# A change to a kernel

A Trainium2 kernel in raw Bass. Each change is traced through the code before it is run; then its result is given, and at the end why.

## The inputs

From the reference program:

~~~python
kernel_name = 'mk_hybrid_d2_jaxref_r8_7b93b3'
~~~

The reference program's inputs, by name, type and shape:

~~~text
L0_attn_a_inputs: float32 [1, 2048, 128]
L0_attn_a_ln1_scale: float32 [128]
L0_attn_a_ln1_bias: float32 [128]
L0_attn_a_wq: float32 [128, 16, 8]
L0_attn_a_wk: float32 [128, 16, 8]
L0_attn_a_wv: float32 [128, 16, 8]
L0_attn_a_wo: float32 [16, 8, 128]
L0_attn_a_ln2_scale: float32 [128]
L0_attn_a_ln2_bias: float32 [128]
L0_attn_a_w1: float32 [128, 512]
L0_attn_a_b1: float32 [512]
L0_attn_a_w2: float32 [512, 128]
L0_attn_a_b2: float32 [128]
L0_attn_b_Wq: float32 [128, 128]
L0_attn_b_Wk: float32 [128, 128]
L0_attn_b_Wv: float32 [128, 128]
L0_attn_b_Wo: float32 [128, 128]
L0_attn_b_rel: float32 [16, 129]
L0_attn_b_ln_gamma: float32 [128]
L0_attn_b_ln_beta: float32 [128]
L0_ffn_router_w: float32 [128, 16]
L0_ffn_wg_r: float32 [16, 128, 32]
L0_ffn_wu_r: float32 [16, 128, 32]
L0_ffn_wd_r: float32 [16, 32, 128]
L0_ffn_wg_s: float32 [2, 128, 64]
L0_ffn_wu_s: float32 [2, 128, 64]
L0_ffn_wd_s: float32 [2, 64, 128]
L1_attn_a_ln_gamma: float32 [128]
L1_attn_a_ln_beta: float32 [128]
L1_attn_a_w_qkv: float32 [128, 384]
L1_attn_a_w_out: float32 [128, 128]
L1_attn_a_qkscale: float32 []
L1_attn_b_W_qkv: float32 [384, 128]
L1_attn_b_W_o: float32 [128, 128]
L1_ffn_Wqkv: float32 [6, 128, 3072]
L1_ffn_q_scale: float32 [6, 64]
L1_ffn_k_scale: float32 [6, 64]
L1_ffn_Wo: float32 [6, 1024, 128]
L1_ffn_ln_g: float32 [6, 128]
L1_ffn_ln_b: float32 [6, 128]
L1_ffn_W1: float32 [6, 128, 682]
L1_ffn_b1: float32 [6, 682]
L1_ffn_W2: float32 [6, 341, 128]
L1_ffn_b2: float32 [6, 128]
~~~

## The kernel

This version passes the check below. Parts that the changes do not touch are left out, as marked.

~~~python
import itertools
from contextlib import ExitStack, contextmanager
import numpy as np
import concourse.bass as bass
from concourse import mybir
F32 = mybir.dt.float32
BF16 = mybir.dt.bfloat16
U32 = mybir.dt.uint32
ALU = mybir.AluOpType
ACT = mybir.ActivationFunctionType
AX = mybir.AxisListType
P = 128
T = 2048
NT = T // P
GW = 512
NG = T // GW
H = 16
DH = P // H
QUADS = H // 4
# ... lines 20 to 22 left out
LAYERS = 6
LH = 16
# ... lines 25 to 31 left out
PAD = WIN + 1
# ... lines 33 to 37 left out
def phase(nc, *names):
    with ExitStack() as ctx:
        sems = [ctx.enter_context(nc.semaphore(name=n, num=SEM_BASE + i)) for i, n in enumerate(names)]
        with nc.Block() as block:
            yield (block, *sems)
        nc.all_engine_barrier(sems_to_clear=range(SEM_BASE, SEM_BASE + len(names)))
def group(g):
    return slice(g * GW, (g + 1) * GW)
def load_constants(nc, pairs):
    with phase(nc, "loaded") as (block, loaded):
        @block.sync
        def _(sp):
            for dst, src in pairs:
                sp.dma_start(dst, src).then_inc(loaded, 16)
            sp.wait_ge(loaded, 16 * len(pairs))
def layer_norm(nc, c, src, dst, eps, gamma=None, beta=None, shift_from=None):
    with ExitStack() as ctx:
# ... lines 55 to 60 left out
        with phase(nc, "mean_ready", "centered", "squared", "var_ready", "log_ready", "rstd_ready",
# ... lines 62 to 65 left out
            def _(pe):
                def mean_of(g):
# ... lines 68 to 71 left out
                    pe.matmul(mean[:, g % 2, :], c.mean_w[:], src[:, group(g)],
                              start=True, stop=True).then_inc(mean_ready, 1)
                mean_of(0)
                for g in range(NG):
                    if g + 1 < NG:
# ... lines 77 to 90 left out
            def _(act):
                act.preload_act_table_set("natural_log_exp_and_others")
                for g in range(NG):
# ... lines 94 to 96 left out
                    act.activation(sq[:, g % 2, :], xc[:, group(g)], ACT.Square).then_inc(squared, 1)
                    if g >= 1:
                        rstd(act, g - 1)
                rstd(act, NG - 1)
            @block.vector
            def _(dve):
                def center(g):
# ... lines 104 to 106 left out
                    dve.tensor_tensor(xc[:, group(g)], src[:, group(g)], mean[:, g % 2, :],
                                      ALU.subtract).then_inc(centered, 1)
                if shift_from is not None:
                    for g in range(NG):
                        for rows, at in ((slice(0, HALF), PAD), (slice(HALF, P), PAD - 1)):
                            m = dve.tensor_copy(src[rows, group(g)], shift_from[rows, at + g * GW:at + (g + 1) * GW])
                        m.then_inc(taken, 1)
                center(0)
                for g in range(NG):
                    if g + 1 < NG:
# ... lines 117 to 119 left out
                    dve.tensor_tensor(dst[:, group(g)], xc[:, group(g)], rs[:, g % 2, :],
                                      ALU.mult).then_inc(normed, 1)
                    if gamma is not None:
                        dve.wait_ge(normed, g + 1)
                        dve.tensor_scalar(dst[:, group(g)], dst[:, group(g)], gamma, beta,
                                          ALU.mult, ALU.add).then_inc(scaled, 1)
def performer(nc, c, w, xn, ot):
    with ExitStack() as ctx:
        def sb(name, shape, dt=F32):
            return ctx.enter_context(on_chip(nc.sbuf_tensor, name, shape, dt))
# ... lines 130 to 144 left out
        with phase(nc, "init", "tile_in", "projected", "features", "kz_ready", "scored", "masked",
# ... lines 146 to 161 left out
            def _(pe):
                def tile(t):
# ... lines 164 to 177 left out
                    for q in range(QUADS):
# ... lines 179 to 192 left out
            def _(act):
                def tile(t):
                    act.wait_ge(attended, t + 1)
                    act.activation(ot[:, :, bass.ds(t * P, P)], o_ps[:].rearrange("p (q n) -> p q n", q=QUADS),
# ... lines 197 to 228 left out
def normalise_heads(nc, c, ot, at):
    with ExitStack() as ctx:
# ... lines 231 to 234 left out
        with phase(nc, "turned", "inverted", "divided", "back", "stored") as (
                block, turned, inverted, divided, back, stored):
            @block.tensor
            def _(pe):
                def turn(t):
                    if t >= 2:
                        pe.wait_ge(divided, t - 1)
                    for q in range(QUADS):
                        m = pe.transpose(tps[:, t % 2, q * P:(q + 1) * P], ot[:, q, t * P:(t + 1) * P], c.ident[:])
                    m.then_inc(turned, 1)
                turn(0)
                for t in range(NT):
                    if t + 1 < NT:
                        turn(t + 1)
# ... lines 249 to 266 left out
            def _(act):
                for g in range(NG):
                    act.wait_ge(back, 4 * g + 4)
                    act.activation(at[:, group(g)], aps[:, g % 2, :], ACT.Copy).then_inc(stored, 1)
def project_add(nc, w, src, dst, more):
    with ExitStack() as ctx:
        tmp = ctx.enter_context(on_chip(nc.sbuf_tensor, "pa_tmp", [P, T], F32))
        y = ctx.enter_context(on_chip(nc.psum_tensor, "pa_y", [P, NG, GW], F32))
        with phase(nc, "projected", "summed") as (block, projected, summed):
            @block.tensor
            def _(pe):
                for g in range(NG):
                    pe.matmul(y[:, g, :], w[:], src[:, group(g)], start=True, stop=True).then_inc(projected, 1)
            @block.vector
            def _(dve):
                n = 0
                for g in range(NG):
                    dve.wait_ge(projected, g + 1)
                    last = y[:, g, :]
                    for k, m in enumerate(more):
                        to = dst if k == len(more) - 1 else tmp
                        if k:
                            dve.wait_ge(summed, n)
                        dve.tensor_tensor(to[:, group(g)], last, m[:, group(g)], ALU.add).then_inc(summed, 1)
                        n += 1
                        last = to[:, group(g)]
def gelu_mlp(nc, c, w, xn, x1, x):
    with ExitStack() as ctx:
# ... lines 295 to 298 left out
        with phase(nc, "up", "gelu_done", "down", "biased", "summed") as (
                block, up, gelu_done, down, biased, summed):
            @block.tensor
            def _(pe):
                def first(g):
                    for j in range(4):
                        if g >= 1:
                            pe.wait_ge(gelu_done, 4 * g - 3 + j)
                        pe.matmul(hp[:, j, :], w.w1[:, j * P:(j + 1) * P], xn[:, group(g)],
                                  start=True, stop=True).then_inc(up, 1)
                first(0)
                for g in range(NG):
                    if g + 1 < NG:
# ... lines 312 to 320 left out
            def _(act):
                for g in range(NG):
# ... lines 323 to 329 left out
            def _(dve):
                for g in range(NG):
# ... lines 332 to 334 left out
                    dve.scalar_tensor_tensor(out=tmp[:], in0=yp[:, g % 2, :], scalar=c.v("a_b2"),
                                             in1=x1[:, group(g)], op0=ALU.add, op1=ALU.add).then_inc(biased, 1)
                    dve.wait_ge(biased, g + 1)
                    dve.tensor_tensor(x[:, group(g)], x[:, group(g)], tmp[:], ALU.add).then_inc(summed, 2)
def experts(nc, c, w, xn, x):
    with ExitStack() as ctx:
        def sb(name, shape, dt=F32):
            return ctx.enter_context(on_chip(nc.sbuf_tensor, name, shape, dt))
        comb_t = sb("moe_comb_t", [E, T])
        with ExitStack() as ctx2:
# ... lines 345 to 356 left out
            ct = ctx2.enter_context(on_chip(nc.psum_tensor, "moe_ct", [P, NG, GW], F32))
            with phase(nc, "routed", "shifted", "exps", "step", "comb_ready", "turned", "stored") as (
                    block, routed, shifted, exps, step, comb_ready, turned, stored):
# ... lines 360 to 369 left out
                def _(act):
# ... lines 371 to 373 left out
                    for g in range(NG):
                        act.activation(comb_t[:, group(g)], ct[0:E, g, :], ACT.Copy).then_inc(stored, 1)
                @block.vector
                def _(dve):
# ... lines 378 to 380 left out
                    def then(ins):
                        nonlocal n
                        n += 1
                        ins.then_inc(step, 1)
                        dve.wait_ge(step, n)
                    dve.wait_ge(routed, 1)
                    then(dve.tensor_reduce(st[:], lg[:], AX.X, ALU.max))
                    dve.tensor_tensor(pr[:], lg[:], spread(st[:, :, None]), ALU.subtract).then_inc(shifted, 1)
                    dve.wait_ge(exps, 1)
                    then(dve.tensor_reduce(st[:], pr[:], AX.X, ALU.add))
# ... lines 391 to 408 left out
        with ExitStack() as ctx3:
# ... lines 410 to 413 left out
            with phase(nc, "up_ready", "silu_done", "gated", "h_ready", "down", "summed") as (
                    block, up_ready, silu_done, gated, h_ready, down, summed):
                @block.tensor
                def _(pe):
                    def chunk(g, j):
# ... lines 419 to 423 left out
                        pe.matmul(gp[:, n % 2, :], wg, xn[:, group(g)], start=True, stop=True)
                        if j < 4:
                            pe.matmul(cp[:, n % 2, :], c.sel[:, j, :], comb_t[:, group(g)], start=True, stop=True)
                        pe.matmul(up[:, n % 2, :], wu, xn[:, group(g)], start=True, stop=True).then_inc(up_ready, 1)
# ... lines 428 to 435 left out
                    for g in range(NG):
# ... lines 437 to 440 left out
                    downs(NG - 1)
                @block.scalar
                def _(act):
                    for n in range(5 * NG):
# ... lines 445 to 448 left out
                def add_y(dve, g):
                    dve.wait_ge(down, g + 1)
                    dve.tensor_tensor(x[:, group(g)], yp[:, g % 2, :], x[:, group(g)], ALU.add).then_inc(summed, 1)
                @block.vector
                def _(dve):
                    for g in range(NG):
# ... lines 455 to 470 left out
                    add_y(dve, NG - 1)
def split_parts(nc, x, dram):
    with ExitStack() as ctx:
        parts = [ctx.enter_context(on_chip(nc.sbuf_tensor, f"sp_p{i}", [P, T], BF16)) for i in range(3)]
        rest = ctx.enter_context(on_chip(nc.sbuf_tensor, "sp_rest", [P, T], F32))
        with phase(nc, "rounded", "left", "stored") as (block, rounded, left, stored):
            @block.scalar
            def _(act):
                act.activation(parts[0][:], x[:], ACT.Copy).then_inc(rounded, 1)
                act.wait_ge(left, 1)
                act.activation(parts[1][:], rest[:], ACT.Copy).then_inc(rounded, 1)
            @block.vector
            def _(dve):
                dve.wait_ge(rounded, 1)
                dve.tensor_tensor(rest[:], x[:], parts[0][:], ALU.subtract).then_inc(left, 1)
                dve.wait_ge(left, 1)
                dve.wait_ge(rounded, 2)
                dve.tensor_tensor(parts[2][:], rest[:], parts[1][:], ALU.subtract).then_inc(left, 1)
            @block.sync
            def _(sp):
                sp.wait_ge(rounded, 1)
                sp.dma_start(dram[0], parts[0][:]).then_inc(stored, 16)
                sp.wait_ge(rounded, 2)
                sp.dma_start(dram[1], parts[1][:]).then_inc(stored, 16)
                sp.wait_ge(left, 2)
                sp.dma_start(dram[2], parts[2][:]).then_inc(stored, 16)
                sp.wait_ge(stored, 48)
def values(nc, wv, xn, v):
    with ExitStack() as ctx:
        vp = ctx.enter_context(on_chip(nc.psum_tensor, "va_ps", [P, NG, 4, P], F32))
        with phase(nc, "init", "projected", "stored") as (block, init, projected, stored):
            @block.tensor
            def _(pe):
                for t in range(NT):
                    m = pe.matmul(vp[:, t // 4, t % 4, :], xn[:, t * P:(t + 1) * P], wv[:], start=True, stop=True)
                    if t % 4 == 3:
                        m.then_inc(projected, 1)
            @block.gpsimd
            def _(pool):
                pool.memset(v[:], 1.0).then_inc(init, 1)
            @block.vector
            def _(dve):
                dve.wait_ge(init, 1)
                for g in range(NG):
                    dve.wait_ge(projected, g + 1)
                    dve.tensor_copy(v[:, 4 * g:4 * g + 4, 0:H * VW].rearrange("p t (h d) -> p t h d", h=H)[:, :, :, 0:DH],
                                    vp[:, g].rearrange("p t (h d) -> p t h d", h=H)).then_inc(stored, 1)
def near_tables(nc, c, io):
    n = 3 * P
    with ExitStack() as ctx:
        rel = ctx.enter_context(on_chip(nc.sbuf_tensor, "nt_rel", [H, 2, P + 1], F32))
        ext = ctx.enter_context(on_chip(nc.sbuf_tensor, "nt_ext", [H, 2, n], F32))
        rest = ctx.enter_context(on_chip(nc.sbuf_tensor, "nt_rest", [H, 2, n], F32))
        parts = ctx.enter_context(on_chip(nc.sbuf_tensor, "nt_parts", [H, 3, 2, n], BF16))
        with phase(nc, "loaded", "step", "stored") as (block, loaded, step, stored):
            @block.sync
            def _(sp):
                sp.dma_start(rel[:], io["rel"]).then_inc(loaded, 16)
                sp.wait_ge(step, 9)
                sp.dma_start(io["s_ext"].rearrange("a h k n -> h a k n"), parts[:]).then_inc(stored, 16)
                sp.wait_ge(stored, 16)
            @block.vector
            def _(dve):
                k = 0
                def then(ins):
                    nonlocal k
                    k += 1
                    ins.then_inc(step, 1)
                    dve.wait_ge(step, k)
                then(dve.memset(ext[:], 0.0))
                then(dve.memset(ext[:, 0, 0:P - 1], NEG))
                then(dve.memset(ext[:, 1, 2 * P:n], NEG))
                dve.wait_ge(loaded, 16)
                then(dve.tensor_scalar(ext[:, 0, P - 1:2 * P], rel[:, 0, :], rel[:, 0, P:P + 1], None, ALU.subtract))
                then(dve.tensor_scalar(ext[:, 1, P - 1:2 * P], rel[:, 1, :], rel[:, 0, P:P + 1], None, ALU.subtract))
                then(dve.tensor_copy(parts[:, 0], ext[:]))
                then(dve.tensor_tensor(rest[:], ext[:], parts[:, 0], ALU.subtract))
# ... lines 548 to 559 stand in the diff
        def sb(name, shape, dt=F32):
            return ctx.enter_context(on_chip(nc.sbuf_tensor, name, shape, dt))
        qs = sb("ca_q", [P, 2, 4, T], BF16)
# ... lines 563 to 572 stand in the diff
        a_ps = ctx.enter_context(on_chip(nc.psum_tensor, "ca_a", [P, 2, 2 * GW], F32))
# ... lines 574 to 585 stand in the diff
                pool.memset(qs[:].rearrange("p a h t -> p (a h t)").bitcast(F32), 0.0).then_inc(cleared, 1)
                pool.memset(ks[:].rearrange("p a h t -> p (a h t)").bitcast(F32), 0.0).then_inc(cleared, 1)
                pool.wait_ge(cleared, 2)
                pool.memset(ks[M_ROW:M_ROW + 3], 1.0).then_inc(cleared, 1)
            @block.sync
            def _(sp):
                def load(q):
                    for a in range(3):
                        for b in range(3):
                            r = (3 * a + b) * DH
                            for dst, src, part in ((qs, io["s_q"], a), (ks, io["s_k"], b)):
                                heads = src[part, q * 32:q * 32 + 32, :].rearrange("(h d) t -> d h t", h=4)
                                sp.dma_start(dst[r:r + DH, q % 2], heads).then_inc(loaded[q % 2], 16)
                    sp.dma_start(qs[M_ROW:M_ROW + 3, q % 2].rearrange("p h t -> p (h t)"),
                                 io["c_zero"]).then_inc(loaded[q % 2], 16)
                    if near:
                        e = io["s_ext"]
                        for h in range(4):
                            for part in range(3):
                                for k, dst in ((1, near_a), (0, near_b)):
# ... lines 606 to 625 stand in the diff
                    pe.wait_ge(loaded[q % 2], 16 * loads * (q // 2 + 1))
                def near_add(out, side, q, h, cols):
                    for k in range(n_near):
                        if near:
                            rhs = (near_a if side == "a" else near_b)[:, q % 2, h, k, cols]
                        else:
                            rhs = c.mask_a[:] if side == "a" else c.mask_b[:]
# ... lines 633 to 643 stand in the diff
                        at = a_ps[:, u % 2, lo - s * 2 * GW:hi - s * 2 * GW]
                        m = pe.matmul(at, qs[:, q % 2, h, i * P:(i + 1) * P], ks[:, q % 2, h, lo:hi],
                                      start=True, stop=True, skip_group_check=True)
                        first = max(lo, P * (i - 1 if near else i), 0)
                        if first < hi:
                            c0 = first - P * (i - 1)
# ... lines 650 to 664 stand in the diff
                    off = max(0, j - 4 * g) * P
                    pe.wait_ge(b_exp, 4 * s + 4)
                    if j == 0 and q * NG + g >= 2:
                        pe.wait_ge(o_stored, q * NG + g - 1)
                    for h in range(4):
                        m = pe.matmul(o_ps[32 * h:32 * h + 32, g % 2, off:GW],
                                      v[:, j, (4 * q + h) * VW:(4 * q + h) * VW + 32],
                                      pt[:, s % 3, h, off:GW], start=(j == 0), stop=(j == 4 * g + 3),
                                      skip_group_check=True)
                    m.then_inc(b_out, 1)
                def step_b(q, n, a_from, a_to):
                    g, j = STEPS_B[n]
                    off = max(0, j - 4 * g) * P
                    for h in range(4):
                        k = q * nb + 4 * n + h
                        if k >= 2:
                            pe.wait_ge(b_exp, k - 1)
                        m = pe.matmul(s_ps[:, k % 2, off:GW], ks[:, q % 2, h, j * P:(j + 1) * P],
                                      qs[:, q % 2, h, g * GW + off:(g + 1) * GW],
                                      start=True, stop=True, skip_group_check=True)
                        lo, hi = max(j, 4 * g), min(j + (2 if near else 1), 4 * g + 4)
                        if lo < hi:
                            m = near_add(s_ps[:, k % 2, lo * P - g * GW:hi * P - g * GW], "b", q, h,
# ... lines 688 to 713 stand in the diff
                for q in range(QUADS):
                    for n, (g, j) in enumerate(STEPS_B):
                        s = q * len(STEPS_B) + n
                        off = max(0, j - 4 * g) * P
                        if s >= 3:
                            act.wait_ge(b_out, s - 2)
                        for h in range(4):
                            k = 4 * s + h
                            act.wait_ge(b_scored, k + 1)
                            act.activation(pt[:, s % 3, h, off:GW], s_ps[:, k % 2, off:GW],
                                           ACT.Exp).then_inc(b_exp, 1)
# ... lines 725 to 773 stand in the diff
def turns_before(k):
    return 0 if isinstance(k, int) and k < 2 else (k - 2) * 10 + 4
def local_attention(nc, c, lw, xa, xb, prefetch):
    with ExitStack() as ctx:
        def sb(name, shape, dt=F32):
            return ctx.enter_context(on_chip(nc.sbuf_tensor, name, shape, dt))
        xs = sb("la_xs", [P, 2, KZ])
        raw = sb("la_raw", [P, CH, GW])
        sq = sb("la_sq", [P, 2, GW])
        tm = sb("la_tm", [P, 2, GW])
        rp = sb("la_rp", [P, 2, CH, GW])
        ss = sb("la_ss", [P, 2 * LH])
        lg = sb("la_lg", [P, 2 * LH])
        rn = sb("la_rn", [P, 2 * LH])
        qt = sb("la_qt", [P, LH // 2, P])
        kz = sb("la_kz", [P, 2, LH, KZ])
        mx = sb("la_mx", [P, LH])
        pw = sb("la_p", [P, LH, KEYS])
        pts = sb("la_pts", [KEYS, LH, P])
        vx = sb("la_vx", [KEYS, 2, 2, LH, KEYS])
        rec = sb("la_rec", [P, LH])
        otok = sb("la_otok", [P, INNER])
        ots = sb("la_ots", [P, LH // 2, P])
        proj = ctx.enter_context(on_chip(nc.psum_tensor, "la_proj", [P, 2, GW], F32))
        ring = ctx.enter_context(on_chip(nc.psum_tensor, "la_ring", [P, 2, GW], F32))
        so = ctx.enter_context(on_chip(nc.psum_tensor, "la_so", [P, 4, GW], F32))
        so_heads = so[:, :, 0:4 * KEYS].rearrange("p b (j n) -> p b j n", j=4)
        y_ps = so[:, 3, 4 * KEYS:GW]
        def heads(a):
            return a.rearrange("p (b j) n -> p b j n", b=2)
        with phase(nc, "init", "xs_ready", "projected", "raw_ready", "sq_ready",
                   "scaled_cos", "scaled_sin", "rotated", "squares_summed", "clamped", "logged",
                   "norms_ready", "normed", "turned", "q0_stored", "q1_stored", "k_even_stored",
                   "k_odd_stored", "w_stored", "o_stored",
                   "k_before", "scored", "max_ready", "shifted", "weights_ready", "values_ready",
                   "weighted", "inverted", "out_ready", "y_ready", "y_added", "scaled_tables",
                   "fetched") as (
                block, init, xs_ready, projected, raw_ready, sq_ready, scaled_cos,
                scaled_sin, rotated, squares_summed, clamped, logged, norms_ready, normed, turned,
                q0_stored, q1_stored, k_even_stored, k_odd_stored, w_stored, o_stored, k_before, scored, max_ready, shifted,
                weights_ready, values_ready, weighted, inverted, out_ready, y_ready, y_added,
                scaled_tables, fetched):
            @block.sync
            def _(sp):
                n = prefetch(sp, fetched)
                sp.wait_ge(fetched, 16 * n)
            def pipeline(eng, step):
                step(0, 0, True, False, False)
                step(1, 1, True, True, False)
                step(2, 0, True, True, True)
                step(3, 1, True, True, True)
                with eng.Fori(4, NT - 1, 2) as k:
                    step(k, 0, True, True, True)
                    step(k + 1, 1, True, True, True)
                step(NT, 0, False, True, True)
                step(NT + 1, 1, False, False, True)
            def since(k, n):
                return not isinstance(k, int) or k >= n
            @block.tensor
            def _(pe):
                def step(k, par, a, b, c_):
                    kb, pb, kc, pc = k - 1, 1 - par, k - 2, par
                    def project(i):
                        if not a:
                            return
# ... lines 839 to 881 left out
                    def score(half_heads):
# ... lines 883 to 887 left out
                        for i in (2 * half_heads, 2 * half_heads + 1):
                            pe.matmul(so[:, i, 0:4 * KEYS], c.ident_b[:], mask[:], start=True, stop=False,
# ... lines 890 to 941 left out
                    if c_:
                        if b:
                            pe.wait_ge(shifted, kb * 2 + 2)
                        pe.wait_ge(o_stored, kc * 2 + 2)
# ... lines 946 to 950 left out
                pipeline(pe, step)
            @block.scalar
            def _(act):
                def step(k, par, a, b, c_):
# ... lines 955 to 986 left out
                    def exponentials(half_heads):
# ... lines 988 to 990 left out
                        part = pw[:, 8 * half_heads:8 * half_heads + 8, :]
                        act.activation(part, part, ACT.Exp).then_inc(weights_ready, 1)
# ... lines 993 to 1015 left out
                    if c_:
                        for i in range(2):
# ... lines 1018 to 1020 left out
                            act.activation(ots[:, 4 * i:4 * i + 4, :],
                                           ring[:, i, :].rearrange("p (j n) -> p j n", j=4),
                                           ACT.Copy).then_inc(o_stored, 1)
# ... lines 1024 to 1037 left out
                pipeline(act, step)
            @block.vector
            def _(dve):
                def add_y(kc):
                    dve.wait_ge(y_ready, kc + 1)
                    at = bass.ds(kc * P + PAD, P)
                    dve.tensor_tensor(xb[:, at], y_ps, xa[:, at], ALU.add).then_inc(y_added, 1)
                def step(k, par, a, b, c_):
                    kb, pb, kc, pc = k - 1, 1 - par, k - 2, par
                    t0 = turns_before(k)
                    def rotate(i):
# ... lines 1049 to 1061 left out
                        dve.tensor_reduce(ss[:, 8 * i:8 * i + 8],
                                          sq[:, i % 2, :].rearrange("p (h d) -> p h d", h=8),
                                          AX.X, ALU.add).then_inc(squares_summed, 1)
# ... lines 1065 to 1080 left out
                    def shift(half_heads):
# ... lines 1082 to 1087 left out
                        dve.tensor_reduce(mx[:, eight].rearrange("p (b j) -> p b j", b=2), so_heads[:, banks], AX.X,
                                          ALU.max).then_inc(max_ready, 1)
                        dve.wait_ge(max_ready, n)
                        dve.tensor_tensor(heads(pw[:, eight]), so_heads[:, banks],
                                          heads(mx[:, eight, None].to_broadcast([P, 8, KEYS])),
                                          ALU.subtract).then_inc(shifted, 1)
# ... lines 1094 to 1129 left out
                pipeline(dve, step)
                add_y(NT - 1)
            @block.gpsimd
            def _(pool):
# ... lines 1134 to 1137 left out
                def step(k, par, a, b, c_):
# ... lines 1139 to 1181 left out
                pipeline(pool, step)
def local_ffn(nc, c, lw, xn, xb, xa, prefetch):
    with ExitStack() as ctx:
        def sb(name, shape):
            return ctx.enter_context(on_chip(nc.sbuf_tensor, name, shape, F32))
# ... lines 1187 to 1191 left out
        with phase(nc, "up", "gelu_done", "h_ready", "down", "added", "fetched") as (
                block, up, gelu_done, h_ready, down, added, fetched):
            @block.sync
            def _(sp):
                n = prefetch(sp, fetched)
                sp.wait_ge(fetched, 16 * n)
            @block.tensor
            def _(pe):
                def chunk(g, j):
# ... lines 1201 to 1204 left out
                    pe.matmul(gp[0:m, n % 2, :], lw.w1[:, FF + j * P:FF + j * P + m], xn[:, group(g)],
                              start=True, stop=True)
                    pe.matmul(ap[0:m, n % 2, :], lw.w1[:, j * P:j * P + m], xn[:, group(g)],
# ... lines 1208 to 1216 left out
                for g in range(NG):
# ... lines 1218 to 1221 left out
                downs(NG - 1)
            @block.scalar
            def _(act):
                for n in range(3 * NG):
# ... lines 1226 to 1232 left out
            def _(dve):
# ... lines 1234 to 1238 left out
                for g in range(NG):
# ... lines 1240 to 1249 left out
                add_y(NG - 1)
def project_qk(nc, c, kind, w, xn, qk):
    n = 2 * NG
    scale = float(1 / np.sqrt(np.float32(DH)))
    with ExitStack() as ctx:
        def sb(name, shape):
            return ctx.enter_context(on_chip(nc.sbuf_tensor, name, shape, F32))
# ... lines 1257 to 1263 left out
        with phase(nc, "projected", "step", "done", "squared", "summed", "clamped", "logged", "norm_ready") as (
                block, projected, step, done, squared, summed, clamped, logged, norm_ready):
            @block.tensor
            def _(pe):
                for u in range(n):
                    x, g = divmod(u, NG)
                    if u >= 2:
                        pe.wait_ge(done, u - 1)
                    m = pe.matmul(own[:, u % 2, :], w[:, x * P:(x + 1) * P], xn[:, group(g)], start=True, stop=True)
                    if kind != "plain":
                        m = pe.matmul(other[:, u % 2, :], w[:, (2 + x) * P:(3 + x) * P], xn[:, group(g)],
                                      start=True, stop=True)
                    m.then_inc(projected, 1)
                    if kind == "channel":
# ... lines 1278 to 1281 left out
            def _(act):
                if kind != "channel":
                    return
                act.preload_act_table_set("natural_log_exp_and_others")
                for u in range(n):
                    act.wait_ge(step, 2 * u + 2)
                    act.activation(t2[:, u % 2, :], qk[:, u // NG, group(u % NG)], ACT.Square).then_inc(squared, 1)
# ... lines 1289 to 1294 left out
            def _(dve):
                for u in range(n):
                    x, g = divmod(u, NG)
                    to = qk[:, x, group(g)]
                    dve.wait_ge(projected, u + 1)
                    if kind == "plain":
                        dve.tensor_scalar(to, own[:, u % 2, :], scale if x == 0 else 1.0, None,
                                          ALU.mult).then_inc(done, 1)
                        continue
                    if kind == "channel":
                        dve.tensor_scalar(t1[:, u % 2, :], other[:, u % 2, :], c.v("ch_sin"), None,
                                          ALU.mult).then_inc(step, 1)
                        dve.wait_ge(step, 2 * u + 1)
                        dve.scalar_tensor_tensor(out=to, in0=own[:, u % 2, :], scalar=c.v("ch_cos"),
                                                 in1=t1[:, u % 2, :], op0=ALU.mult, op1=ALU.add).then_inc(step, 1)
# ... lines 1310 to 1313 left out
                        dve.scalar_tensor_tensor(out=to, in0=to, scalar=c.qkscale[:, 0:1] if x == 0 else 1.0,
                                                 in1=t4[:, u % 2, :], op0=ALU.mult, op1=ALU.mult).then_inc(done, 1)
                        continue
                    dve.tensor_tensor(t1[:, u % 2, :], own[:, u % 2, :], c.rope_cos[:, group(g)], ALU.mult).then_inc(step, 1)
                    dve.tensor_tensor(t2[:, u % 2, :], other[:, u % 2, :], c.rope_sin[:, group(g)], ALU.mult).then_inc(step, 1)
                    dve.wait_ge(step, 3 * u + 2)
                    dve.tensor_tensor(t3[:, u % 2, :], t1[:, u % 2, :], t2[:, u % 2, :], ALU.add).then_inc(step, 1)
                    dve.wait_ge(step, 3 * u + 3)
                    dve.tensor_scalar(to, t3[:, u % 2, :], scale if x == 0 else 1.0, None, ALU.mult).then_inc(done, 1)
def add_into(nc, x, y):
    with phase(nc, "added") as (block, added):
# ... lines 1325 to 1333 left out
def build(nc, io, out, part):
    root = ExitStack()
    with root:
# ... lines 1337 to 1341 left out
        c.ident_b = keep("ident_b", [P, P], BF16)
# ... lines 1343 to 1346 left out
        def v(name, j=0):
            if name in VECTORS:
                i = VECTORS.index(name) + j
                return c.vecs[:, i:i + 1]
            i = SHAPE_VECTORS.index(name)
            return c.svecs[:, i:i + 1]
        c.v = v
        load_constants(nc, [(x[:], io["tokens"]), (c.ident[:], io["c_ident"]), (c.ident_b[:], io["c_ident_b"]), (c.flip_b[:], io["c_flip_b"]),
                            (c.mean_w[:], io["c_mean"]), (c.vecs[:], io["vecs"]), (c.svecs[:], io["c_svecs"])])
        def performer_layer():
            with ExitStack() as ctx:
# ... lines 1358 to 1362 left out
                at = keep("s1_at", [P, T], ctx=ctx)
                w.wo = keep("s1_wo", [P, P], ctx=ctx)
                with ExitStack() as ctx2:
                    ot = keep("s1_ot", [P, QUADS, T], ctx=ctx2)
# ... lines 1367 to 1375 left out
                    normalise_heads(nc, c, ot, at)
                project_add(nc, w.wo, at, u, [u])
# ... lines 1378 to 1400 left out
        def attention(kind, gamma, beta, w_qk, w_v, w_o, residual):
            with ExitStack() as ctx:
# ... lines 1403 to 1407 left out
                with ExitStack() as ctx2:
# ... lines 1409 to 1415 left out
                    loads = [(wqk[:], io[w_qk]), (wv[:], io[w_v]), (wo[:], io[w_o])]
                    if kind == "channel":
                        c.head_ones = keep("head_ones", [P, P], ctx=ctx2)
                        c.qkscale = keep("qkscale", [P, 1], ctx=ctx2)
                        loads += [(c.head_ones[:], io["c_head_ones"]),
                                  (c.qkscale[:], io["c_scale"])]
                    if kind == "position":
                        c.rope_cos = keep("rope_cos", [P, T], ctx=ctx2)
                        c.rope_sin = keep("rope_sin", [P, T], ctx=ctx2)
                        loads += [(c.rope_cos[:], io["c_rope_cos"]), (c.rope_sin[:], io["c_rope_sin"])]
                    load_constants(nc, loads)
                    project_qk(nc, c, kind, wqk, xn, qk)
# ... lines 1428 to 1430 left out
                if kind == "plain":
                    near_tables(nc, c, io)
                with ExitStack() as ctx2:
                    ot = keep("s3_ot", [P, QUADS, T], ctx=ctx2)
                    with ExitStack() as ctx3:
                        if kind != "plain":
# ... lines 1437 to 1439 left out
                        causal_attention(nc, c, io, vv, ot, kind == "plain")
                    at = keep("s3_at", [P, T], ctx=ctx2)
                    normalise_heads(nc, c, ot, at)
                    project_add(nc, wo, at, x, [x, u] if residual else [x])
        def local_layers():
            with ExitStack() as ctx:
# ... lines 1446 to 1460 left out
                def fetch(pairs):
                    def start(sp, sem):
                        for dst, src in pairs:
                            sp.dma_start(dst, src).then_inc(sem, 16)
# ... lines 1465 to 1468 left out
                with phase(nc, "copied", "cleared") as (block, copied, cleared):
                    @block.gpsimd
                    def _(pool):
                        for b in (xa, xb):
                            pool.memset(b[:, 0:PAD], 0.0).then_inc(cleared, 1)
                            pool.memset(b[:, PAD + T:], 0.0).then_inc(cleared, 1)
# ... lines 1475 to 1495 left out
        for stage in stages[part]:
            stage()
        with phase(nc, "stored") as (block, stored):
            @block.sync
            def _(sp):
                sp.dma_start(out, x[:]).then_inc(stored, 16)
                sp.wait_ge(stored, 16)
# ... lines 1503 to 1561 left out
def lay_out(a):
# ... lines 1563 to 1600 left out
    qs, ks = r["L1_ffn_q_scale"], r["L1_ffn_k_scale"]
    def swap(s):
        return np.concatenate([s[:, LD // 2:], s[:, :LD // 2]], 1)
    scales = np.stack([qs, swap(qs), ks, swap(ks)], 1).reshape(LAYERS, 1, 4 * LD)
# ... lines 1605 to 1610 left out
    for half in range(2):
        part = np.zeros((LAYERS, 3 * P), np.float32)
        part[:, :FF] = r["L1_ffn_b1"][:, half * FF:(half + 1) * FF]
        b[:, 3 * half:3 * half + 3] = part.reshape(LAYERS, 3, P)
# ... lines 1615 to 1617 left out
def program(nc, arrays, part=slice(None)):
    io = {}
    for name, a in arrays.items():
        io[name] = nc.dram_tensor(name, a.shape, mybir.dt.from_np(a.dtype), kind="ExternalInput").ap()
    io["s_q"] = nc.dram_tensor("s_q", (3, P, T), BF16, kind="Internal").ap()
    io["s_k"] = nc.dram_tensor("s_k", (3, P, T), BF16, kind="Internal").ap()
    io["s_ext"] = nc.dram_tensor("s_ext", (3, H, 2, 3 * P), BF16, kind="Internal").ap()
    out = nc.dram_tensor("out", (P, T), F32, kind="ExternalOutput").ap()
    build(nc, io, out, part)
# ... lines 1627 to 1634 left out
~~~

## The check

Each version is built for the chip and then run in the instruction-level simulator with its race detector on. The run must end, and the outputs must be finite and agree with the reference within bounds. A version can fail by a data race, a semaphore race, a deadlock, NaN or inf, wrong values, a read of memory that it has not written, or a refusal by the build. The simulator fills memory that was never written with NaN and refuses most reads of bytes that still belong to an earlier tile.

## Change 1, to the kernel above

~~~diff
--- before.py
+++ after.py
@@ -548,12 +548,30 @@
                 then(dve.tensor_copy(parts[:, 1], rest[:]))
                 then(dve.tensor_tensor(parts[:, 2], rest[:], parts[:, 1], ALU.subtract))
 M_ROW = 96
-UNITS_A = [(h, i, s) for h in range(4) for i in range(NT) for s in range(1 + (i >= 8))]
 STEPS_B = [(g, j) for g in range(NG) for j in range(4 * g + 4)]
-START_A = 4
-def units_at(step):
-    return min(len(UNITS_A), max(0, step + 1 - START_A) * len(UNITS_A) // (len(STEPS_B) - START_A - 2) + 1
-               if step >= START_A else 0)
+def scan_events():
+    events = []
+    for q in range(QUADS):
+        for g in range(NG):
+            blocks = [("block", q, g, h, i, s) for i in range(4 * g, 4 * g + 4) for h in range(4)
+                      for s in range(1 + (i >= 8))]
+            if events:
+                blocks.insert(2, ("turn",) + turn)
+            events += blocks
+            turn = (q, g)
+    return events + [("turn",) + turn]
+EVENTS = scan_events()
+def scan_schedule(lead=4, most=3):
+    steps = QUADS * len(STEPS_B)
+    done = []
+    for n in range(steps):
+        q, m = divmod(min(n + lead, steps - 1), len(STEPS_B))
+        done.append(EVENTS.index(("turn", q, STEPS_B[m][0])) + 1)
+    for n in range(steps - 2, -1, -1):
+        done[n] = max(done[n], done[n + 1] - most)
+    return done
+EVENTS_BY = scan_schedule()
+EVENTS_FIRST = EVENTS_BY[0]
 def causal_attention(nc, c, io, v, ot, near):
     n_near = 3 if near else 1
     with ExitStack() as ctx:
@@ -563,10 +581,10 @@
         ks = sb("ca_k", [P, 2, 4, T], BF16)
         pt = sb("ca_p", [P, 3, 4, GW])
         mx = sb("ca_mx", [P, 4, NT, 2])
-        negm = sb("ca_negm", [P, 4 * NT])
-        rest = sb("ca_rest", [P, 4 * NT])
-        mp = sb("ca_mp", [P, 3, 4 * NT], BF16)
-        mt = sb("ca_mt", [4 * NT, 3, P], BF16)
+        negm = sb("ca_negm", [P, 4, 4])
+        rest = sb("ca_rest", [P, 4, 4])
+        mp = sb("ca_mp", [P, 3, 4, 4], BF16)
+        mt = sb("ca_mt", [4, 2, 3, GW], BF16)
         if near:
             near_a = sb("ca_near_a", [P, 2, 4, 3, 2 * P], BF16)
             near_b = sb("ca_near_b", [P, 2, 4, 3, 2 * P], BF16)
@@ -574,12 +592,12 @@
         s_ps = ctx.enter_context(on_chip(nc.psum_tensor, "ca_s", [P, 2, GW], F32))
         o_ps = ctx.enter_context(on_chip(nc.psum_tensor, "ca_o", [P, 2, GW], F32))
         loads = 18 + 1 + (24 if near else 0)
-        with phase(nc, "cleared", "loaded_even", "loaded_odd", "a_scored", "a_reduced", "combined",
-                   "m_turned", "mt_ready", "m_placed", "b_scored", "b_exp", "b_out",
+        with phase(nc, "cleared", "loaded_even", "loaded_odd", "event_ready", "event_done", "combined",
+                   "m_placed_even", "m_placed_odd", "b_scored", "b_exp", "b_out",
                    "o_stored", "mstep", "mx_cleared") as (
-                block, cleared, loaded_even, loaded_odd, a_scored, a_reduced, combined, m_turned,
-                mt_ready, m_placed, b_scored, b_exp, b_out, o_stored, mstep, mx_cleared):
+                block, cleared, loaded_even, loaded_odd, event_ready, event_done, combined, m_placed_even, m_placed_odd, b_scored, b_exp, b_out, o_stored, mstep, mx_cleared):
             loaded = (loaded_even, loaded_odd)
+            m_placed = (m_placed_even, m_placed_odd)
             nb = 4 * len(STEPS_B)
             @block.gpsimd
             def _(pool):
@@ -606,20 +624,22 @@
                                     row = e[part, 4 * q + h, k, 0:2 * P]
                                     skew = bass.AP(row.tensor, row.offset, [[1, P], [1, 2 * P]])
                                     sp.dma_start(dst[:, q % 2, h, part, :], skew).then_inc(loaded[q % 2], 16)
-                def place(q):
-                    sp.wait_ge(mt_ready, q + 1)
+                def place(q, g):
+                    n = q * NG + g
+                    sp.wait_ge(event_done, EVENTS.index(("turn", q, g)) + 1)
+                    sp.wait_ge(loaded[q % 2], 16 * loads * (q // 2 + 1))
                     for part in range(3):
-                        sp.dma_start(qs[M_ROW + part:M_ROW + part + 1, q % 2].rearrange("o h (i n) -> o (h i) n", n=P),
-                                     mt[:, part, :]).then_inc(m_placed, 16)
+                        sp.dma_start(qs[M_ROW + part:M_ROW + part + 1, q % 2, :, group(g)],
+                                     mt[:, n % 2, part, :]).then_inc(m_placed[n % 2], 16)
                 sp.wait_ge(cleared, 3)
                 load(0)
-                load(1)
-                place(0)
-                for q in range(1, QUADS):
-                    place(q)
-                    if q + 1 < QUADS:
-                        sp.wait_ge(b_out, q * len(STEPS_B))
-                        load(q + 1)
+                for q in range(QUADS):
+                    for g in range(NG):
+                        if g == 2 and q + 1 < QUADS:
+                            if q:
+                                sp.wait_ge(b_out, q * len(STEPS_B))
+                            load(q + 1)
+                        place(q, g)
             @block.tensor
             def _(pe):
                 def wait_loaded(q):
@@ -633,11 +653,22 @@
                         m = pe.matmul(out, (c.flip_b if near else c.ident_b)[:], rhs, start=False,
                                       stop=True, skip_group_check=True)
                     return m
-                def unit_a(q, n):
-                    h, i, s = UNITS_A[n]
-                    u = q * len(UNITS_A) + n
+                def event(u):
                     if u >= 2:
-                        pe.wait_ge(a_reduced, u - 1)
+                        pe.wait_ge(event_done, u - 1)
+                    kind, q, g, *block_of = EVENTS[u]
+                    if kind == "turn":
+                        pe.wait_ge(combined, q * NG + g + 1)
+                        for part in range(3):
+                            for i in range(4):
+                                at = part * GW + i * P
+                                m = pe.transpose(a_ps[0:4, u % 2, :].bitcast(BF16)[:, at:at + P],
+                                                 mp[:, part, :, i], c.ident_b[:])
+                        m.then_inc(event_ready, 1)
+                        return
+                    h, i, s = block_of
+                    if g == 0 and h == 0 and i == 0:
+                        wait_loaded(q)
                     end = min(P * (i + 1), (s + 1) * 2 * GW)
                     for lo in range(s * 2 * GW, end, GW):
                         hi = min(lo + GW, end)
@@ -650,15 +681,7 @@
                             cols = slice(c0, c0 + hi - first)
                             out = a_ps[:, u % 2, first - s * 2 * GW:hi - s * 2 * GW]
                             m = near_add(out, "a", q, h, cols)
-                    m.then_inc(a_scored, 1)
-                def turn_m(q):
-                    u = (q + 1) * len(UNITS_A) - 1
-                    pe.wait_ge(combined, q + 1)
-                    pe.wait_ge(a_reduced, u + 1)
-                    for part in range(3):
-                        m = pe.transpose(a_ps[0:4 * NT, 0, :].bitcast(BF16)[:, part * P:(part + 1) * P],
-                                         mp[:, part, :], c.ident_b[:])
-                    m.then_inc(m_turned, 1)
+                    m.then_inc(event_ready, 1)
                 def outputs(q, n):
                     g, j = STEPS_B[n]
                     s = q * len(STEPS_B) + n
@@ -688,26 +711,20 @@
                                          slice((lo - j) * P, (hi - j) * P))
                         m.then_inc(b_scored, 1)
                         for x in range(a_from + (a_to - a_from) * h // 4, a_from + (a_to - a_from) * (h + 1) // 4):
-                            unit_a(q + 1, x)
+                            event(x)
                         if h == 1 and n:
                             outputs(q, n - 1)
                 pe.wait_ge(cleared, 3)
-                wait_loaded(0)
-                for n in range(len(UNITS_A)):
-                    unit_a(0, n)
-                turn_m(0)
+                for u in range(EVENTS_FIRST):
+                    event(u)
+                done = EVENTS_FIRST
                 for q in range(QUADS):
-                    pe.wait_ge(m_placed, 48 * (q + 1))
-                    done = 0
-                    for n in range(len(STEPS_B)):
-                        to = units_at(n) if q + 1 < QUADS else 0
-                        if to and not done:
-                            wait_loaded(q + 1)
+                    for n, (g, j) in enumerate(STEPS_B):
+                        to = EVENTS_BY[q * len(STEPS_B) + n]
+                        if j == 0:
+                            pe.wait_ge(m_placed[g % 2], 48 * ((q * NG + g) // 2 + 1))
                         step_b(q, n, done, to)
                         done = to
-                    if q + 1 < QUADS:
-                        assert done == len(UNITS_A)
-                        turn_m(q + 1)
                     outputs(q, len(STEPS_B) - 1)
             @block.scalar
             def _(act):
@@ -725,49 +742,51 @@
             @block.vector
             def _(dve):
                 dve.memset(mx[:], -3e38).then_inc(mx_cleared, 1)
-                def reduce_a(q, n):
-                    h, i, s = UNITS_A[n]
-                    u = q * len(UNITS_A) + n
+                def event(u):
+                    kind, q, g, *block_of = EVENTS[u]
+                    dve.wait_ge(event_ready, u + 1)
+                    if kind == "turn":
+                        n = q * NG + g
+                        if n >= 2:
+                            dve.wait_ge(m_placed[n % 2], 48 * (n // 2))
+                        dve.tensor_copy(mt[:, n % 2], a_ps[0:4, u % 2, :].bitcast(BF16)[:, 0:3 * GW]
+                                        .rearrange("r (a n) -> r a n", a=3)).then_inc(event_done, 1)
+                        return
+                    h, i, s = block_of
                     width = min(P * (i + 1), (s + 1) * 2 * GW) - s * 2 * GW
-                    dve.wait_ge(a_scored, u + 1)
                     if u == 0:
                         dve.wait_ge(mx_cleared, 1)
                     dve.tensor_reduce(mx[:, h, i, s:s + 1], a_ps[:, u % 2, 0:width], AX.X,
-                                      ALU.max).then_inc(a_reduced, 1)
-                def combine(q):
-                    dve.wait_ge(a_reduced, (q + 1) * len(UNITS_A))
-                    dve.tensor_reduce(negm[:], mx[:].rearrange("p h i s -> p (h i) s"), AX.X, ALU.max,
+                                      ALU.max).then_inc(event_done, 1)
+                    if i % 4 == 3 and h == 3 and s == int(i >= 8):
+                        combine(u, q, g)
+                def combine(u, q, g):
+                    n = q * NG + g
+                    dve.wait_ge(event_done, u + 1)
+                    dve.tensor_reduce(negm[:], mx[:, :, 4 * g:4 * g + 4, :], AX.X, ALU.max,
                                       negate=True).then_inc(mstep, 1)
-                    dve.wait_ge(mstep, 4 * q + 1)
-                    dve.tensor_copy(mp[:, 0, :], negm[:]).then_inc(mstep, 1)
-                    dve.wait_ge(mstep, 4 * q + 2)
-                    dve.tensor_tensor(rest[:], negm[:], mp[:, 0, :], ALU.subtract).then_inc(mstep, 1)
-                    dve.wait_ge(mstep, 4 * q + 3)
-                    dve.tensor_copy(mp[:, 1, :], rest[:]).then_inc(mstep, 1)
-                    dve.wait_ge(mstep, 4 * q + 4)
-                    dve.tensor_tensor(mp[:, 2, :], rest[:], mp[:, 1, :], ALU.subtract).then_inc(combined, 1)
-                    dve.wait_ge(m_turned, q + 1)
-                    if q:
-                        dve.wait_ge(m_placed, 48 * q)
-                    dve.tensor_copy(mt[:], a_ps[0:4 * NT, 0, :].bitcast(BF16)[:, 0:3 * P]
-                                    .rearrange("r (a n) -> r a n", a=3)).then_inc(mt_ready, 1)
+                    dve.wait_ge(mstep, 4 * n + 1)
+                    dve.tensor_copy(mp[:, 0], negm[:]).then_inc(mstep, 1)
+                    dve.wait_ge(mstep, 4 * n + 2)
+                    dve.tensor_tensor(rest[:], negm[:], mp[:, 0], ALU.subtract).then_inc(mstep, 1)
+                    dve.wait_ge(mstep, 4 * n + 3)
+                    dve.tensor_copy(mp[:, 1], rest[:]).then_inc(mstep, 1)
+                    dve.wait_ge(mstep, 4 * n + 4)
+                    dve.tensor_tensor(mp[:, 2], rest[:], mp[:, 1], ALU.subtract).then_inc(combined, 1)
                 def store_o(q, g):
                     dve.wait_ge(b_out, q * len(STEPS_B) + sum(4 * x + 4 for x in range(g + 1)))
                     dve.tensor_copy(ot[:, q, group(g)], o_ps[:, g % 2, :]).then_inc(o_stored, 1)
-                for n in range(len(UNITS_A)):
-                    reduce_a(0, n)
-                combine(0)
+                for u in range(EVENTS_FIRST):
+                    event(u)
+                done = EVENTS_FIRST
                 for q in range(QUADS):
-                    done = 0
                     for n, (g, j) in enumerate(STEPS_B):
-                        to = units_at(n) if q + 1 < QUADS else 0
+                        to = EVENTS_BY[q * len(STEPS_B) + n]
                         for x in range(done, to):
-                            reduce_a(q + 1, x)
+                            event(x)
                         done = to
                         if g and j == 1:
                             store_o(q, g - 1)
-                    if q + 1 < QUADS:
-                        combine(q + 1)
                     store_o(q, NG - 1)
 CH = 4
 KZ = WIN + P
~~~

### Trace

1. Hunks in order.
 - Hunk 1: `UNITS_A`, `START_A` and `units_at` become `EVENTS`, `EVENTS_BY` and `EVENTS_FIRST`.
 - Hunk 2: `negm`, `rest` and `mp` shrink to one group of 4 heads by 4 tiles; `mt` becomes `[4, 2, 3, GW]`.
 - Hunk 3: semaphores become `event_ready`, `event_done` and `m_placed_even/odd`.
 - Hunk 4 (SP): `place(q, g)`, and `load(q + 1)` moves to `g == 2`.
 - Hunks 5 and 6 (PE): `event(u)` holds blocks and turns, on `a_ps` slot `u % 2`.
 - Hunk 7 (PE): events are spread over steps, with an `m_placed` wait at `j == 0`.
 - Hunk 8 (DVE): `event`, `combine` and the step loop.

2. The event list. Groups have 16, 16, 32 and 32 blocks, which is 96 per `q`, the old unit count. With the turn inserted at position 2, turn(0,0) is event 18, turn(0,1) 35, turn(0,2) 68 and turn(0,3) 101. Each later `q` adds 100, except turn(3,3), which is appended last as event 399. The total is 400.

3. The schedule. There are 160 steps. Raw `done` is 36 for n=0..7, 69 for 8..19, 102 for 20..35, 119 for 36..39, 136 for 40..47 and 169 from 48. The backward pass with `most=3` gives `done[0]` = 69-24 = 45, `done[8]` = 69, `done[20]` = 102, and `done[40]` = 169-24 = 145. `EVENTS_FIRST` is 45, so turns 18 and 35 run before step 0. `EVENTS_BY[159]` is 400, so every event is issued. PE and DVE both walk the same list from 45. At step 0 `a_from` equals `a_to` equals 45, an empty range.

4. Can PE overwrite an `a_ps` slot that DVE still reads? Event u waits `event_done` at u-1, so events 0..u-2 are finished, including the last user of slot `u % 2`. Each slot is `2 * GW` fp32, two whole banks, so the other slot's reader is in other banks. DVE waits `event_ready` at u+1, which PE raises on the event's last matmul or transpose. The Trainium skill's TensorE page states that matmuls complete in program order, so that one increment covers all of them.

5. The turn's PSUM shape. `at = part * GW + i * P` in bf16 runs to 2*512+384+128 = 1536, or 3072 bytes. Parts 0 and 1 fill bank 0 (1024 bf16) and part 2 begins bank 1; no 256-byte output crosses a bank. Does a later transpose harm an earlier one in the same bank? The PSUM page says a 2-byte transpose clears bits, not data, and overwrites; unit-step runs of 128 starting on a word boundary land in place. The input `mp[:, part, :, i]` is [128, 4] at step 4, partitions in dim 0, and the output is [4, 128]. DVE reads 1536 bf16 per partition, all written, from four partitions, all written.

6. Is the M layout right? `mt[h, n%2, part, i*P + p]` holds `mp[p, part, h, i]`. The DMA destination is `[1, 4, 512]`, indexed head then token in the group; the source is `[4, 512]`, head then token. The orders match, and the leading 1 was in the old transfer too, as [1, 64, 128] against [64, 128]. The source takes its partitions from dim 0.

7. `combine` trigger. Blocks are ordered i, h, s, so the last block of a group is i=4g+3, h=3, s=`int(i >= 8)`: for g=1 that is (7, 3, 0), for g=2 (11, 3, 1). The condition fires exactly once per group. The reduce reads `mx[:, :, 4g:4g+4, :]`; entries with i<8, s=1 hold the memset -3e38, covered by the `mx_cleared` wait at u=0. `dve.wait_ge(event_done, u + 1)` covers the writes. `mstep` gains 4 per group, matching the 4n+1..4n+4 waits.

8. Are the single-buffered `negm`, `rest` and `mp` overwritten early? combine n+1 follows turn n on DVE, since the turn sits at position 2 of group n+1. DVE waits that turn's `event_ready`, and PE raised it after waiting `combined` and reading `mp`. So the final subtraction of combine n and all transposes precede the next writes.

9. `mt` reuse and counting. Turn n writes `mt[:, n % 2]` after `m_placed[n % 2]` reaches 48*(n//2): n=2 needs 48, n=3 needs 48, n=15 needs 336. Could increments of two placements mix to meet a wait early? place(n+2) starts only after turn n+2 is done, which waited for place n in full, so each threshold has one set of increments. PE's wait at step (q, g, 0) is 48*(n//2+1): 48 for n=0, 96 for n=2, 384 for n=15. `g % 2` equals `n % 2` because NG is 4.

10. M rows in `qs` must be zero while blocks score. Blocks of group g read only `i * P` columns of that group; place(q, g) writes only `group(g)`, after the turn that follows all of them. Later groups' columns keep the `c_zero` load. Could that load land after a placement? `sp.wait_ge(loaded[q % 2], ...)` in `place` closes it. Step_b of group g reads `group(g)` columns, already placed; a placement of g+1 in flight touches other bytes.

11. Reload. `load(q + 1)` with q≥1 waits `b_out` at 40q, so all B steps of q-1, which last read that half of `qs`, `ks` and `near_b`, are over; its A blocks, which read `near_a`, and placements came earlier, through PE's own waits. `load(1)` writes a fresh half after `cleared` 3.

12. Is there a cycle? PE needs loaded(1) at event 99, about step 24; SP issues load(1) after place(0,1), needing only event 35. loaded(2) is needed at event 199, in step 60; SP needs place(1,1) (event 135, run before step 40) and `b_out` 40, issued after step 39. For q=3, event 299 falls near step 100, against `b_out` 80. Turn(1,2), event 168, needs place(1,0), which needs event 118 and load(1). Turn(2,0), event 218, needs place(1,2), which needs `b_out` 40. None looks forward.

13. DVE order against PE. At (g, 1) DVE finishes that step's events, then `store_o(q, g - 1)` waits for outputs issued in step (g, 0). PE in step (g, 1) calls outputs of (g, 0), waiting `o_stored` for the group before the previous one, stored at (g-1, 1), or for g=1 at the previous `q`'s end. A turn's `combined` comes from three events earlier, before any blocking store. The wait at `j == 0` concerns a turn at least four steps old.

14. Space and names. `mt` grows from 768 to 6144 bytes per partition while the others shrink, a net of about 4.6 KiB; left-out allocations prevent a full sum, and the visible large ones are far below the limit. PSUM is unchanged at 8 banks. The fourteen semaphore names match the unpacked tuple, and no removed name is left in printed code.

15. Weighing. No fault was found in ordering, shape or value. The riskiest new access is the place(q, g) write into `qs` M rows beside running PE reads; it is closed by the wait on the turn's `event_done` and PE's `m_placed` wait at `j == 0`. The forecast is a pass, with remaining doubt in left-out lines.

Verdict before the run: it passes the check (chance of passing: 84 in 100).

### Result

The version passed the check.

## Why change 1 passed

A near version failed with a semaphore race:

~~~text
SemaphoreRace: PE (I-2737) waits for semaphore $116 m_placed >= 48, which can be met by SP (I-2254) (incremented it to 16), SP (I-2255) (incremented it to 32), SP (I-2256) (incremented it to 48) and also by SP (I-2259) (incremented it to 64), SP (I-2260) (incremented it to 80), SP (I-2261) (incremented it to 96): on hardware the wait may pass after either.
~~~

From that version to this one:

~~~diff
--- before.py
+++ after.py
@@ -594,8 +594,9 @@
         loads = 18 + 1 + (24 if near else 0)
         with phase(nc, "cleared", "loaded_even", "loaded_odd", "event_ready", "event_done", "combined",
-                   "m_placed", "b_scored", "b_exp", "b_out",
+                   "m_placed_even", "m_placed_odd", "b_scored", "b_exp", "b_out",
                    "o_stored", "mstep", "mx_cleared") as (
-                block, cleared, loaded_even, loaded_odd, event_ready, event_done, combined, m_placed, b_scored, b_exp, b_out, o_stored, mstep, mx_cleared):
+                block, cleared, loaded_even, loaded_odd, event_ready, event_done, combined, m_placed_even, m_placed_odd, b_scored, b_exp, b_out, o_stored, mstep, mx_cleared):
             loaded = (loaded_even, loaded_odd)
+            m_placed = (m_placed_even, m_placed_odd)
             nb = 4 * len(STEPS_B)
             @block.gpsimd
@@ -630,5 +631,5 @@
                     for part in range(3):
                         sp.dma_start(qs[M_ROW + part:M_ROW + part + 1, q % 2, :, group(g)],
-                                     mt[:, n % 2, part, :]).then_inc(m_placed, 16)
+                                     mt[:, n % 2, part, :]).then_inc(m_placed[n % 2], 16)
                 sp.wait_ge(cleared, 3)
                 load(0)
@@ -722,5 +723,5 @@
                         to = EVENTS_BY[q * len(STEPS_B) + n]
                         if j == 0:
-                            pe.wait_ge(m_placed, 48 * (q * NG + g + 1))
+                            pe.wait_ge(m_placed[g % 2], 48 * ((q * NG + g) // 2 + 1))
                         step_b(q, n, done, to)
                         done = to
@@ -748,5 +749,5 @@
                         n = q * NG + g
                         if n >= 2:
-                            dve.wait_ge(m_placed, 48 * (n - 1))
+                            dve.wait_ge(m_placed[n % 2], 48 * (n // 2))
                         dve.tensor_copy(mt[:, n % 2], a_ps[0:4, u % 2, :].bitcast(BF16)[:, 0:3 * GW]
                                         .rearrange("r (a n) -> r a n", a=3)).then_inc(event_done, 1)
~~~

The easiest thing to break was the count that guards the M rows. Both turn(0,0), event 18, and turn(0,1), event 35, lie below `EVENTS_FIRST`, which is 45. SP may therefore start place(0,0) and place(0,1) before anything orders the first against the second.

In the near version both raised one `m_placed`. The message shows PE's wait for 48 open to the increments to 16, 32 and 48 and to those to 64, 80 and 96. `place` is the only code that raises `m_placed`, by 16 three times a call, so these are place(0,0) and place(0,1). The message shows the rule broken: among DMAs in flight on one semaphore, an increment that a wait does not count must be ordered after the wait or after the increments that it counts, and those of place(0,1) are ordered after neither. The Trainium skill's DMA page gives the same ground: two DMAs in flight on one semaphore can fill each other's count.

Here `.then_inc(m_placed[n % 2], 16)` gives neighbouring placements separate semaphores. The next placement on the same one is n+2. DVE's `dve.wait_ge(m_placed[n % 2], 48 * (n // 2))` holds turn n+2 until placement n is complete, and `place` waits for that turn's `event_done`. So PE's `48 * ((q * NG + g) // 2 + 1)` can be met only by a finished placement: 48 for n=0, 96 for n=2. The same DVE wait protects the reused half of `mt`. Behaviour on a chip: not run.

The trace in hindsight. The forecast was right. Step 9 decided it: it asked whether "increments of two placements mix" and closed this with the parity index and the DVE wait before turn n+2. The near run confirms that this was the real risk.

Step 12 is false in "about step 24": `done[19]` is 99 and `done[20]` is 102, so event 99 is issued in step 20. The order it argues still holds. Step 13 is false for one turn in "three events earlier": turn(3,3) is event 399, directly after the last block, so its `combined` comes from one event earlier. Its "at least four steps old" is false for turn(0,0): that turn is issued before step 0, and PE waits for its placement at step 0, so no step lies between; the wait is still met, since place(0,0) needs only that turn and `load(0)`.

The pass settles the space doubt of step 14, whose total rested on left-out allocations, and, for the simulator, the absence of a deadlock argued in steps 12 and 13.

To carry over. When one placement per quad becomes several that may be in flight together, check for each wait on a DMA semaphore that every increment it does not count is ordered after the wait or after the increments that it counts; here two semaphores by parity and the wait before `mt` is reused do this.
